# A change to a kernel

A Trainium2 kernel in raw Bass. Each change is traced through the code before it is run; then its result is given, and at the end why.

## The inputs

From the reference program:

~~~python
kernel_name = 'mk_seq_preln_d2_jaxref_r8_bd11f4'
~~~

The reference program's inputs, by name, type and shape:

~~~text
L0_attn_x: float32 [4, 256, 256]
L0_attn_Wqkv: float32 [256, 384]
L0_attn_bqkv: float32 [384]
L0_attn_Wout: float32 [256, 256]
L0_attn_bout: float32 [256]
L0_ffn_gate_w: float32 [32, 256]
L0_ffn_Wg: float32 [32, 256, 96]
L0_ffn_Wu: float32 [32, 256, 96]
L0_ffn_Wd: float32 [32, 96, 256]
L0_ffn_cWg: float32 [16, 256, 128]
L0_ffn_cWu: float32 [16, 256, 128]
L0_ffn_cWd: float32 [16, 128, 256]
L1_attn_w_in: float32 [256, 256]
L1_attn_b_in: float32 [256]
L1_attn_fm_in_w: float32 [1024, 256]
L1_attn_fm_conv_w: float32 [512, 4]
L1_attn_fm_conv_b: float32 [512]
L1_attn_fm_xproj_w: float32 [160, 512]
L1_attn_fm_dt_w: float32 [512, 128]
L1_attn_fm_dt_b: float32 [512]
L1_attn_fm_A_log: float32 [512, 16]
L1_attn_fm_D: float32 [512]
L1_attn_fm_out_w: float32 [256, 512]
L1_attn_bm_in_w: float32 [1024, 256]
L1_attn_bm_conv_w: float32 [512, 4]
L1_attn_bm_conv_b: float32 [512]
L1_attn_bm_xproj_w: float32 [160, 512]
L1_attn_bm_dt_w: float32 [512, 128]
L1_attn_bm_dt_b: float32 [512]
L1_attn_bm_A_log: float32 [512, 16]
L1_attn_bm_D: float32 [512]
L1_attn_bm_out_w: float32 [256, 512]
L1_attn_ln_g: float32 [256]
L1_attn_ln_b: float32 [256]
L1_attn_w_out: float32 [256, 256]
L1_attn_b_out: float32 [256]
L1_ffn_lut: float32 [16]
L1_ffn_gate_idx: int32 [688, 256]
L1_ffn_up_idx: int32 [688, 256]
L1_ffn_down_idx: int32 [256, 688]
~~~

## The kernel

This version passes the check below. Parts that the changes do not touch are left out, as marked.

~~~python
from contextlib import ExitStack
import numpy as np
import concourse.bass as bass
from concourse import mybir
ALU = mybir.AluOpType
ACT = mybir.ActivationFunctionType
AX = mybir.AxisListType
F32 = mybir.dt.float32
F32R = mybir.dt.float32r
U32 = mybir.dt.uint32
I32 = mybir.dt.int32
P = 128
D = 256
KC = D // P
NSEQ, SEQ = 4, 256
T = NSEQ * SEQ
NB = T // P
HALF = 512
NH = T // HALF
# ... lines 20 to 24 left out
NEXP, TOPK, INTER = 32, 4, 96
# ... lines 26 to 33 left out
DI, DS, DCONV, DTR = 512, 16, 4, 128
DB = DI // P
PADC = DCONV - 1
SEGC = SEQ + 2 * PADC
SEGS = SEQ + 1
FI = 688
FB = [(m * P, min(P, FI - m * P)) for m in range((FI + P - 1) // P)]
LUT = 16
LUTW = KC * FI * 2 + len(FB) * D
LCH = 860
assert MOE_K * LCH >= LUTW and 2 * MOE_IT == LUT
START = 5
class Core:
    def __init__(self, nc, ctx):
        self.nc, self.ctx, self.used, self.at, self.size = nc, ctx, [], {}, {}
    def sem(self, name):
        self.used.append(self.nc.alloc_semaphore(name=name))
        return self.used[-1]
    def counters(self, prefix, names, by):
        found = [self.sem(prefix + n) for n in names.split()]
        for s in found:
            by.sem_inc(s, START)
# ... lines 56 to 62 left out
    def sb(self, ctx, name, shape, dt=F32):
        made = ctx.enter_context(self.nc.sbuf_tensor(name, shape, dt))
        self.size[made.name] = 4 * int(np.prod(shape[1:]))
        self.at[made.name] = self.nc.sbuf_base - self.size[made.name]
        return made
    def over(self, name, shape, under, dt=F32, skip=0):
        assert skip + np.prod(shape[1:]) * 4 <= self.size[under.name] and self.size[under.name] % 32 == 0
        return self.nc.alloc_sbuf_tensor_at(name, shape, dt, offset=self.at[under.name] + skip)
    def sb_twice(self, ctx, name, shape, over, over_shape):
        under = self.sb(ctx, name, shape)
        size = 4 * int(np.prod(shape[1:]))
        assert size % 32 == 0 and np.prod(over_shape[1:]) <= np.prod(shape[1:])
        return under, self.nc.alloc_sbuf_tensor_at(over, over_shape, F32R, offset=self.nc.sbuf_base - size)
# ... lines 76 to 79 left out
def constants(c, g):
    nc = c.nc
    s_set, s_const = c.sem("s_set"), c.sem("s_const")
    with nc.Block() as block:
        @block.gpsimd
        def _(e):
            e.memset(g.ident[:, :], 0.0).then_inc(s_set, 1)
            e.memset(g.gmask[:, :], 1.0).then_inc(s_set, 1)
            e.iota(g.iota_e[:, :], [[1, NEXP]], base=0, channel_multiplier=0,
                   allow_small_or_imprecise_dtypes=True).then_inc(s_const, 1)
            e.iota(g.iota_l[:, :], [[1, LUT]], base=0, channel_multiplier=0,
                   allow_small_or_imprecise_dtypes=True).then_inc(s_const, 1)
            e.wait_ge(s_set, 2)
            e.affine_select(out=g.ident[:, :], in_=g.ident[:, :], compare_op=ALU.not_equal, fill=1.0,
                            base=0, pattern=[[-1, P]], channel_multiplier=1).then_inc(s_const, 1)
            e.affine_select(out=g.gmask[:, :], in_=g.gmask[:, :], compare_op=ALU.is_ge, fill=0.0,
                            base=0, pattern=[[-HD, 8]], channel_multiplier=1).then_inc(s_set, 1)
            e.wait_ge(s_set, 3)
            e.affine_select(out=g.gmask[:, :], in_=g.gmask[:, :], compare_op=ALU.is_ge, fill=0.0,
                            base=HD - 1, pattern=[[HD, 8]], channel_multiplier=-1).then_inc(s_const, 1)
            e.wait_ge(s_const, 4)
def layernorm(c, g, name, src, feat=None, hi=None, lo=None, loads=None, stats=None,
              beside=None, xn=None):
    nc = c.nc
    sem = lambda n: c.sem(f"{name}_{n}")
    s_stat, s_aggr, s_var, s_sd, s_r, s_xn, s_tp, s_ev, s_hi, s_lo = map(
        sem, "stat aggr var sd r xn tp ev hi lo".split())
    with ExitStack() as ctx:
# ... lines 108 to 115 left out
        with nc.Block() as block:
            @block.sync
            def _(e):
                if beside:
                    beside()
            @block.vector
            def _(e):
# ... lines 123 to 155 left out
            def _(e):
                e.wait_ge(s_var, 1)
                e.activation(sd, var, ACT.Sqrt).then_inc(s_sd, 1)
                for k in range(KC):
                    if k in vector_copies:
                        continue
                    e.wait_ge(s_tp, NB * (k + 1))
                    if hi is not None:
                        e.activation(hi[:, k, :], ps[:, k, :], ACT.Copy).then_inc(s_hi, 1)
                    else:
                        e.activation(feat[:, k, :], ps[:, k, :], ACT.Copy).then_inc(s_ev, 1)
                for k in range(KC) if hi is not None and feat is not None else ():
                    e.wait_ge(s_lo, k + 1)
                    e.activation(feat[:, k, :], ps[:, k, :], ACT.Copy).then_inc(s_ev, 1)
            @block.tensor
            def _(e):
                for k in range(KC):
                    for n in range(NB):
                        e.wait_ge(s_xn, n + 1)
                        e.transpose(ps[:, k, n * P:(n + 1) * P], xn[:, n, k * P:(k + 1) * P],
                                    g.ident[:, :]).then_inc(s_tp, 1)
def attention(c, g, wt, beside):
    nc = c.nc
    sem = c.sem
# ... lines 180 to 189 left out
    with ExitStack() as ctx:
# ... lines 191 to 194 left out
        with ExitStack() as pctx:
# ... lines 196 to 202 left out
            with nc.Block() as block:
                @block.sync
                def _(e):
                    beside()
                @block.tensor
                def _(e):
                    e.wait_ge(wt.at_in, wt.at_n)
                    def rows(ps, w):
                        for h in range(NH):
                            for k in range(KC):
                                mm = e.matmul(ps[:, h * HALF:(h + 1) * HALF], w[:, k, :],
                                              g.feat[:, k, h * HALF:(h + 1) * HALF], start=k == 0, stop=k == KC - 1)
                        return mm
                    rows(kps, wt.wk2).then_inc(s_k, 1)
                    for j in range(HJ):
                        if j >= 2:
                            e.wait_ge(s_ql, j - 1)
                        rows(qps[j % 2], wt.wq2[:, :, j * P:(j + 1) * P]).then_inc(s_q, 1)
                    for n in range(NB):
                        for k in range(KC):
                            mm = e.matmul(vps[:, n, :], g.feat[:, k, n * P:(n + 1) * P], wt.wv[:, k, :],
                                          start=k == 0, stop=k == KC - 1)
                    mm.then_inc(s_v, 1)
                @block.gpsimd
                def _(e):
                    e.tensor_tensor(m2[:, :], g.gmask[:, 0:GROUPS], g.gmask[:, GROUPS:], ALU.add).then_inc(s_km, 1)
                    e.wait_ge(wt.at_in, wt.at_n)
                    e.tensor_tensor(g.x[:, :, :], g.x[:, :, :],
                                    wt.bout[:, :].unsqueeze(1).broadcast_to([P, NB, D]), ALU.add).then_inc(s_xb, 1)
                @block.vector
                def _(e):
                    e.wait_ge(s_k, 1)
                    e.tensor_scalar(kf[:, :], kps[:, :], wt.bk[:, 0:1], 1.0 / HD, ALU.add, ALU.mult).then_inc(s_kf, 1)
                    e.wait_ge(s_kh, 1)
                    e.tensor_tensor(klf[:, :], kf[:, :], khf[:, :].bitcast(F32), ALU.subtract).then_inc(s_kl, 1)
                    e.wait_ge(s_kl, 1)
                    e.wait_ge(s_km, 1)
                    for i in range(GROUPS):
                        e.tensor_scalar(kl[:, i, :], klf[:, :], m2[:, i:i + 1], None, ALU.mult).then_inc(s_kd, 1)
                        e.wait_ge(s_qh, i + 1)
                        e.scalar_tensor_tensor(qs[KV:P, i, :], qps[i % 2][KV:P, :], wt.bq2[KV:P, i:i + 1],
                                               qs[KV:P, i, :].bitcast(F32), ALU.add, ALU.subtract).then_inc(s_ql, 1)
                    e.wait_ge(s_v, 1)
                    e.tensor_tensor(v[:, :, :], vps[:, :, :],
                                    wt.bv[:, :].unsqueeze(1).broadcast_to([P, NB, KV]), ALU.add).then_inc(s_ve, 1)
                @block.scalar
                def _(e):
                    e.wait_ge(s_kf, 1)
                    e.activation(khf[:, :], kf[:, :], ACT.Copy).then_inc(s_kh, 1)
                    e.wait_ge(s_km, 1)
                    for j in range(HJ):
                        e.wait_ge(s_q, j + 1)
                        e.activation(qs[:, j, :], qps[j % 2][:, :], ACT.Identity,
                                     bias=wt.bq2[:, j:j + 1]).then_inc(s_qh, 1)
                        e.wait_ge(s_kh, 1)
                        e.activation(kh[:, j, :], khf[:, :].bitcast(F32), ACT.Copy,
                                     scale=m2[:, j:j + 1]).then_inc(s_ke, 1)
# ... lines 260 to 289 left out
        with nc.Block() as block:
            @block.gpsimd
            def _(e):
# ... lines 293 to 312 left out
            def _(e):
# ... lines 314 to 362 left out
            def _(e):
# ... lines 364 to 390 left out
            def _(e):
# ... lines 392 to 418 left out
def routing(c, g, dram, wt, ex):
# ... lines 420 to 423 left out
    with ExitStack() as ctx:
# ... lines 425 to 430 left out
        xp = c.sb(ctx, "xp", [P, NB, NEXP])
# ... lines 432 to 438 left out
        with nc.Block() as block:
            @block.sync
            def _(e):
                e.dma_start(ex.wr[:, 0, :], dram["moe_w"][0, :, :]).then_inc(ex.s_w[0], 16)
                e.dma_start(ex.lut_i[:, 0:LUTW], dram["lut_idx"]).then_inc(ex.lut_in, 16)
                e.wait_ge(s_te, 1)
                e.dma_start(dram["cw"], ex.cwT[:, :]).then_inc(ex.cw_out, 16)
            @block.tensor
            def _(e):
# ... lines 448 to 467 left out
            def _(e):
# ... lines 469 to 512 left out
            def _(e):
                e.memset(mean[:, :], 1.0 / D).then_inc(s_1d, 1)
                for zero in (ex.ah[:, ex.ZA, :], ex.al[:, ex.ZA, :], ex.wh[:, ex.ZW, :], ex.wl[:, ex.ZW, :]):
                    e.memset(zero.bitcast(F32), 0.0).then_inc(ex.s_z, 1)
                e.memset(g.lutw[:, :], 0.0).then_inc(ex.s_z, 1)
                e.memset(g.lut_f[:, LUTW:], 0.0).then_inc(ex.s_z, 1)
            @block.scalar
            def _(e):
                e.wait_ge(wt.late_in, wt.late_n)
                for k in range(KC):
                    e.activation(gw[:, k, :], wt.w_out[:, k, :], ACT.Identity, scale=wt.ln[:, 0, k:k + 1]).then_inc(s_gw, 1)
                e.wait_ge(s_1d, 1)
                for k in range(KC):
                    e.activation(off[:, k, :], mean[:, :], ACT.Identity, scale=wt.ln[:, 1, k:k + 1]).then_inc(s_of, 1)
                ex.split_high(e, 0, 16)
                e.wait_ge(s_sh, 1)
                e.activation(xp[:, :, :], xp[:, :, :], ACT.Exp).then_inc(s_ex, 1)
# ... lines 530 to 536 left out
    ex.wh, ex.wl = (c.sb(ctx, n, [P, MOE_K, MOE_WN], F32R) for n in ("wh", "wl"))
    ex.ah, ex.al = (c.sb(ctx, n, [P, 3, T], F32R) for n in ("ah", "al"))
# ... lines 539 to 549 left out
def experts(c, g, dram, xh, xl, ex):
    nc = c.nc
    wr, wh, wl, ah, al, s_w, s_wh, s_wl = ex.wr, ex.wh, ex.wl, ex.ah, ex.al, ex.s_w, ex.s_wh, ex.s_wl
    ZA, ZW, split_high, split_low = ex.ZA, ex.ZW, ex.split_high, ex.split_low
    s_c = [c.sem(f"ex_c{k}") for k in range(MOE_K)]
    s_g, s_u, s_d = c.counters("ex_", "g u d", nc.tensor)
    s_tc, s_a, s_le, s_al = c.counters("ex_", "tc a le al", nc.vector)
    s_si, s_ah = c.counters("ex_", "si ah", nc.scalar)
    s_la, = c.counters("ex_", "la", nc.gpsimd)
    s_ye, s_yv, s_yt, s_yx, s_lf = map(c.sem, [f"ex_{n}" for n in "ye yv yt yx lf".split()])
    K, LAST = MOE_K, MOE_IT * MOE_K
    with ExitStack() as ctx:
        cwb = c.sb(ctx, "cwb", [P, 3, T])
        si = c.sb(ctx, "si", [P, 3, T])
# ... lines 564 to 570 left out
        with nc.Block() as block:
            @block.sync
            def _(e):
# ... lines 574 to 594 left out
            def _(e):
                with e.Fori(0, MOE_IT) as j:
                    for k in range(K):
                        n, s = j * K + k, ESLOT[k]
                        e.wait_ge(s_d, START + n)
                        split_high(e, (k + 1) % K, j * 16 + (16 if k < K - 1 else 32))
                        e.wait_ge(s_g, START + n + 1)
                        e.activation(gps[:, :], gps[:, :], ACT.Silu).then_inc(s_si, 1)
                        e.wait_ge(s_d, START + n + 1)
                        e.wait_ge(s_a, START + n + 1)
                        e.activation(ah[:, s, :], ups[:, :], ACT.Copy).then_inc(s_ah, 1)
                e.wait_ge(s_d, START + LAST + 2)
                e.activation(yT[:, 0, :], yps[:, 0, :], ACT.Copy).then_inc(s_ye, 1)
            @block.vector
            def _(e):
# ... lines 610 to 638 left out
            def _(e):
                with e.Fori(0, MOE_IT) as j:
                    for k in range(K):
                        n, s = j * K + k, ESLOT[k]
                        for q in range(2):
                            e.wait_ge(s_le, START + n * 2 + q + 1)
                            e.wait_ge(s_la, START + n * 2 + q)
                            part = g.lutw[:, k * LCH:(k + 1) * LCH]
                            e.tensor_tensor(part, part, lt[:, q, :], ALU.add).then_inc(s_la, 1)
            @block.tensor
            def _(e):
                def rows(ps, slot, part, sem):
                    for h in range(NH):
                        terms = [(w, x, q) for q in range(KC) for w, x in ((wh, xh), (wh, xl), (wl, xh))]
# ... lines 653 to 656 left out
                    mm.then_inc(sem, 1)
                def down(slot, wslot, first=False):
# ... lines 659 to 666 left out
                with e.Fori(0, MOE_IT) as j:
                    for k in range(K):
# ... lines 669 to 672 left out
                        e.wait_ge(s_al, START + n)
                        rows(ups, k, 1, s_u)
                        down(ESLOT[k - 1], (k - 1) % K)
                e.wait_ge(s_al, START + LAST)
# ... lines 677 to 687 left out
NHS = HALF // SEQ
PSTEP = 2 * DS
# ... lines 690 to 692 left out
UBUF, CBUF, PBUF, DABUF = 3, 3, 2, 3
LATE = 2
# ... lines 695 to 700 stand in the diff
        self.program, self.due = program, -1
    def advance(self, step):
        while self.due <= step:
            self.due = next(self.program, NEVER)
    def finish(self):
        self.advance(NEVER - 1)
# ... lines 707 to 724 left out
def mamba_weights(c, dram, dr, w):
# ... lines 726 to 731 left out
    e.dma_start(w.A[:, :, :], chunks("A_log")).then_inc(w.ready, 16)
# ... lines 733 to 735 left out
def in_weights(e, dram, dr, sc):
    e.dma_start(sc.win[:, :, :], dram[dr + "_in_wT"].rearrange("(k p) n -> p k n", p=P)).then_inc(sc.win_in, 16)
def dt_weights(e, dram, dr, sc):
    e.dma_start(sc.xp[:, :, :], dram[dr + "_xproj_wT"].rearrange("(k p) n -> p k n", p=P)).then_inc(sc.xp_in, 16)
    e.dma_start(sc.dtw[:, :], dram[dr + "_dt_wT"]).then_inc(sc.xp_in, 16)
def mamba(c, g, dram, wt, ws, acc, hh, hl, sc):
    nc = c.nc
# ... lines 743 to 749 stand in the diff
    s_rb, s_rc = ([sem(f"row_{n}{i}") for i in range(ROWS)] for n in "bc")
    s_da, s_ub, s_sc, s_hv, s_hp, s_av, s_ap, s_sk, s_g, s_om, s_oa = map(
        sem, "da ub sc hv hp av ap sk g om oa".split())
    xi, sz, dt, u, raw, e1 = sc.xi, sc.sz, sc.dt, sc.u, sc.raw, sc.e1
    RB, RC, uB, hS, hV, hP = sc.RB, sc.RC, sc.uB, sc.hS, sc.hV, sc.hP
    with ExitStack() as ctx:
        ya = [c.ps(ctx, f"ya{i}", [P, HALF]) for i in range(2)]
# ... lines 757 to 761 left out
        half_of = lambda seg: slice(seg % 2 * HALF, (seg % 2 + 1) * HALF)
        GZ = [[ya[0], ya[1], da[1], da[2]], [S0, S2, S0, S2], [S0, S1, S0, S1], [S0, S1, S0, S1]]
        def in_rows(e, k, m, to, done):
            terms = [(wp, x, q) for q in range(KC) for wp, x in ((sc.wh, hh), (sc.wh, hl), (sc.wl, hh))]
# ... lines 766 to 771 left out
        def x_tensor(e, k, m):
            if m:
                e.wait_ge(s_raw, DB * k + m)
            elif k:
                e.wait_ge(s_u, DB * (k - 1) + 2)
# ... lines 777 to 779 left out
        def conv_tensor(e, k, m):
# ... lines 781 to 783 left out
            elif k:
                e.wait_ge(s_u, DB * (k - 1) + 3)
# ... lines 786 to 991 left out
        def dt_scalar(e, k):
# ... lines 993 to 1023 left out
            if k > 1:
# ... lines 1025 to 1027 left out
                copy_z(e, k, 2)
                yield 63
# ... lines 1030 to 1035 stand in the diff
            if seg == 0:
                yield 32
# ... lines 1038 to 1046 left out
            if seg == 0:
# ... lines 1048 to 1057 left out
                in_weights(e, dram, "bm", sc)
                yield 39
# ... lines 1060 to 1065 stand in the diff
                e.wait_ge(s_wp, i + 1)
# ... lines 1067 to 1072 stand in the diff
                e.wait_ge(s_om, KC * k + m + 1)
                from_bank = LB[m] if k == NSEG - 1 else S2
                e.tensor_tensor(acc[:, m, half_of(k)], from_bank[:, :], acc[:, m, half_of(k)], ALU.add).then_inc(s_oa, 1)
        def softplus(e, k, d):
# ... lines 1077 to 1080 left out
            e.tensor_tensor(u[:, k % 2, d, :], DTB[d][:, :], xi[:, k % 2, d, :], ALU.mult).then_inc(s_u, 1)
        def dt_vector(e, k):
# ... lines 1083 to 1090 left out
            if k == 1:
                yield from split_vector(e)
        def side_vector(e, seg):
            if seg:
# ... lines 1095 to 1100 stand in the diff
                mamba_weights(c, dram, "bm", ws[1])
                rows = STEPS // 2
                row = lambda r, at: dram["bc"][at + r % DS:at + r % DS + 1, half_of(r // (SSTEP // 2))].broadcast_to([P, HALF])
                for i in range(rows + BEHIND):
                    if i < rows:
                        if i % (SSTEP // 2) == 0:
                            e.wait_ge(s_bc, 16 * (i // (SSTEP // 2) + 1))
                        if i >= ROWS:
                            e.wait_ge(s_ub, 2 * (i - ROWS) + 2)
                        e.dma_start(RB[:, i % ROWS, :], row(i, 0)).then_inc(s_rb[i % ROWS], 16)
                    r = i - BEHIND
                    if r >= 0:
                        if r >= ROWS:
                            e.wait_ge(s_hv, vector_steps(2 * (r - ROWS) + 2))
                            e.wait_ge(s_hp, pool_steps(2 * (r - ROWS) + 2))
                        e.dma_start(RC[:, r % ROWS, :], row(r, DS)).then_inc(s_rc[r % ROWS], 16)
            @block.gpsimd
            def _(e):
                e.tensor_tensor(g.x[:, :, :], g.x[:, :, :], wt.b_out[:, :].unsqueeze(1).broadcast_to([P, NB, D]),
                                ALU.add).then_inc(s_res, 1)
                e.memset(raw[:, :, :, 0:PADC], 0.0).then_inc(s_pad, 1)
                e.memset(raw[:, :, :, PADC + SEQ:], 0.0).then_inc(s_pad, 1)
                e.memset(sc.zero[:, :], 0.0).then_inc(s_pad, 1)
                e.wait_ge(ws[0].ready, ws[0].count)
                for m in range(DB):
                    for t in range(DCONV):
                        e.tensor_scalar(sc.dg[:, m, t, :], g.ident[:, :], ws[0].cvw[:, m, t:t + 1], None,
                                        ALU.mult).then_inc(s_dg, 1)
                for w in ws:
                    e.wait_ge(w.ready, w.count)
                    for d in range(DB):
                        e.tensor_scalar(w.dD[:, d, :], g.ident[:, :], w.Dv[:, d:d + 1], None,
                                        ALU.mult).then_inc(s_dd, 1)
                e.wait_ge(s_A, 2)
                for w in ws:
                    e.tensor_scalar(w.A[:, :, :], w.A[:, :, :], -1.0, None, ALU.mult).then_inc(s_A, 1)
                for n in range(STEPS + LATE):
                    if n < STEPS:
                        seg, pair, d, b, r, q = place(n)
                        if n % PSTEP < 2:
                            e.wait_ge(s_u, DB * seg + d + 1)
# ... lines 1142 to 1145 left out
                        e.tensor_tensor(uB[:, n % UBUF, :], u[:, seg % 2, d, :], RB[:, q, :],
                                        ALU.mult).then_inc(s_ub, 1)
# ... lines 1148 to 1157 left out
            def _(e):
# ... lines 1159 to 1205 left out
            def _(e):
# ... lines 1207 to 1211 left out
                def product(n):
# ... lines 1213 to 1217 left out
                    e.tensor_tensor(hV[:, k % CBUF, :], da[n % DABUF][:, :], RC[:, q, :], ALU.mult).then_inc(s_hv, 1)
                def gate(pair, b):
                    last, seg, d = (pair + 1) * PSTEP, pair // 2, 2 * (pair % 2) + b
                    e.wait_ge(s_av, vector_steps(last - 1 + b))
                    e.wait_ge(s_ap, pool_steps(last))
                    e.wait_ge(s_sz, seg) if seg else e.wait_ge(s_zc, DB)
                    e.tensor_tensor(sz[:, seg % 2, d, :], ya[b][:, :], sz[:, seg % 2, d, :], ALU.mult).then_inc(s_g, 1)
                for h in range(NH):
                    for m in range(KC):
                        e.wait_ge(s_hh, KC * h + m + 1)
                        hs = half_of(h)
                        e.tensor_tensor(hl[:, m, hs], acc[:, m, hs], hh[:, m, hs].bitcast(F32),
                                        ALU.subtract).then_inc(s_hl, 1)
# ... lines 1231 to 1234 left out
                for n in range(STEPS):
# ... lines 1236 to 1246 left out
                    if on_pool(n):
# ... lines 1248 to 1250 left out
                        e.tensor_tensor_scan(hS[:, k % 2, way], a[:, way], uB[:, n % UBUF, way], 0.0,
                                             ALU.mult, ALU.add).then_inc(s_sc, 1)
                    else:
                        e.tensor_tensor_scan(a[:, way], a[:, way], uB[:, n % UBUF, way], 0.0,
                                             ALU.mult, ALU.add).then_inc(s_sc, 1)
                    if n and not on_pool(n - 1):
                        product(n - 1)
# ... lines 1258 to 1265 stand in the diff
                def add(n, at, done):
                    return e.matmul(ya[n % 2][:, :], g.ident[:, :], at, start=False, stop=False,
                                    skip_group_check=True).then_inc(done, 1)
                for h in range(NH):
                    for m in range(KC):
                        for k in range(KC):
                            mm = e.matmul(INB[h][m][:, :], wt.w_in[:, k, m * P:(m + 1) * P], g.feat[:, k, half_of(h)],
# ... lines 1273 to 1276 left out
                e.wait_ge(s_h, KC * NH)
# ... lines 1278 to 1281 left out
                for pair in range(STEPS // PSTEP):
# ... lines 1283 to 1285 left out
                    e.wait_ge(s_dd, DB * (seg // 2 + 1))
                    begun = 0
                    for i, n in enumerate(summed(pair)):
                        if n % 2 == begun and begun < 2:
                            d = 2 * (pair % 2) + begun
                            if pair:
                                e.wait_ge(s_g, 2 * pair - 1 + begun)
# ... lines 1293 to 1301 left out
                            e.wait_ge(s_hv, k + 1)
                            add(n, hV[:, k % CBUF, :], s_av)
# ... lines 1304 to 1324 stand in the diff
        st, mv = c.sb(ctx, "fo_st", [P, 2, NB, 6]), c.sb(ctx, "fo_mv", [P, 2, NB, 2])
        va, ri, qq = (c.sb(ctx, n, [P, 2, NB]) for n in ("fo_va", "fo_ri", "fo_qq"))
        si, a = c.sb(ctx, "ff_si", [P, 2, HALF]), c.sb(ctx, "ff_a", [P, 2, HALF])
        ah, al = (c.sb(ctx, n, [P, M, T], F32R) for n in ("ff_ah", "ff_al"))
        pt = [c.ps(ctx, f"fo_t{h}", [P, HB, D]) for h in range(NH)]
        pz = [c.ps(ctx, f"fo_z{h}", [P, HB, D]) for h in range(NH)]
        flat = lambda ap: ap[:, :, :].rearrange("p n d -> p (n d)")
        turned = [flat(p).rearrange("p (k t) -> p k t", k=KC) for p in pt]
        gate_up = [[flat(p)[:, i * HALF:(i + 1) * HALF] for i in range(2)] for p in (pz[0], pt[0])]
        down = [pz[1], pt[1]]
        blocks = lambda h: slice(h * HB, (h + 1) * HB)
        half_of = lambda h: slice(h * HALF, (h + 1) * HALF)
        with nc.Block() as block:
            @block.tensor
            def _(e):
                def turn(h):
                    for k in range(KC):
                        for n in range(HB):
                            e.wait_ge(s_xn, h * HB + n + 1)
                            mm = e.transpose(turned[h][:, k, n * P:(n + 1) * P], xn[:, h * HB + n, k * P:(k + 1) * P],
                                             g.ident[:, :])
                        mm.then_inc(s_tp, 1)
                def gates(i):
                    h, m = tables[i]
                    o, r = FB[m]
                    if m == 0:
# ... lines 1351 to 1368 stand in the diff
                                for m in some:
                                    if n == 0:
                                        e.wait_ge(s_al, h * M + m + 1)
                                    r = FB[m][1]
                                    at = slice((h * HB + n) * P, (h * HB + n + 1) * P)
                                    for i, (x, w) in enumerate(((ah, dh), (ah, dl), (al, dh))):
                                        mm = e.matmul(down[h][:, n, :], x[0:r, m, at], w[0:r, m, :],
                                                      start=m + i == 0, stop=m == M - 1 and i == 2)
                                if odd and m == M - 1:
                                    mm.then_inc(s_y, 1)
# ... lines 1379 to 1398 left out
            def _(e):
                def variance(l, h, count, done):
# ... lines 1401 to 1403 left out
                    e.wait_ge(s_ag, done * HB)
                    e.tensor_scalar(va[:, l, blocks(h)], mv[:, l, blocks(h), 1], EPS, None, ALU.add).then_inc(s_va, 1)
                def inverse(l, h, count):
                    v, r, q = (x[:, l, blocks(h)] for x in (va, ri, qq))
                    e.wait_ge(s_r, count)
                    e.tensor_tensor(q, r, r, ALU.mult).then_inc(s_nw, 1)
                    e.wait_ge(s_nw, 4 * count - 3)
                    e.tensor_tensor(q, q, v, ALU.mult).then_inc(s_nw, 1)
                    e.wait_ge(s_nw, 4 * count - 2)
                    e.tensor_scalar(q, q, -0.5, 1.5, ALU.mult, ALU.add).then_inc(s_nw, 1)
                    e.wait_ge(s_nw, 4 * count - 1)
                    e.tensor_tensor(r, r, q, ALU.mult).then_inc(s_nw, 1)
                    e.wait_ge(s_nw, 4 * count)
                def sums_stats(h):
                    e.wait_ge(s_t, h + 1)
                    for n in range(HB):
                        e.bn_stats(st[:, 0, h * HB + n, :], pt[h][:, n, :]).then_inc(s_bs, 1)
                def output(h):
                    e.wait_ge(s_z, h + 1)
                    for n in range(HB):
                        b = h * HB + n
                        e.scalar_tensor_tensor(g.x[:, b, :], pz[h][:, n, :], ri[:, 0, b:b + 1], g.x[:, b, :],
                                               ALU.mult, ALU.add).then_inc(s_x, 1)
                        e.wait_ge(s_x, b + 1)
                        e.bn_stats(st[:, 1, b, :], g.x[:, b, :]).then_inc(s_bs, 1)
                def normal(h):
                    for b in range(h * HB, (h + 1) * HB):
                        e.tensor_scalar(xn[:, b, :], g.x[:, b, :], mv[:, 1, b, 0:1], ri[:, 1, b:b + 1],
                                        ALU.subtract, ALU.mult).then_inc(s_xn, 1)
                def low_x(h):
                    for k in range(KC):
                        e.wait_ge(s_hi, h * KC + k + 1)
# ... lines 1436 to 1448 stand in the diff
                    e.wait_ge(s_ah, i + 1)
                    e.tensor_tensor(al[0:r, m, half_of(h)], a[0:r, i % 2, :], ah[0:r, m, half_of(h)].bitcast(F32),
                                    ALU.subtract).then_inc(s_al, 1)
                def result(h):
                    for n in range(HB):
                        b = h * HB + n
                        e.wait_ge(s_y, b // 2 + 1)
                        e.tensor_tensor(g.x[:, b, :], down[h][:, n, :], g.x[:, b, :], ALU.add).then_inc(s_xo, 1)
# ... lines 1457 to 1474 left out
                for i in range(2, len(tables)):
# ... lines 1476 to 1479 left out
                    if i == M + 3:
                        result(0)
                low(len(tables) - 1)
# ... lines 1483 to 1490 stand in the diff
                    e.activation(r, v, ACT.Ln).then_inc(s_ln, 1)
                    e.wait_ge(s_ln, count)
                    e.activation(r, r, ACT.Exp, scale=-0.5).then_inc(s_r, 1)
                def high_x(h):
                    for k in range(KC):
# ... lines 1496 to 1519 stand in the diff
                e.preload_act_table_set("natural_log_exp_and_others")
                inverse(1, 1, 4)
                for i in range(2, len(tables)):
                    silu(i)
                    high(i - 1)
# ... lines 1525 to 1535 stand in the diff
                    e.wait_ge(s_xo, n + 1)
                    e.dma_start(out[n * P:(n + 1) * P, :], g.x[:, n, :]).then_inc(s_o, 16)
                e.wait_ge(s_o, NB * 16)
class Shared:
    pass
def build(nc, dram, out):
    with ExitStack() as ctx:
# ... lines 1543 to 1546 left out
        g.lutw = c.sb(ctx, "lutw", [P, MOE_K * LCH])
# ... lines 1548 to 1554 left out
        wt = Shared()
        chunks = lambda name: dram[name].rearrange("(k p) n -> p k n", p=P)
        wt.gate, wt.w_in, wt.w_out = (c.sb(ctx, n, [P, KC, w]) for n, w in
                                      (("gate", NEXP), ("w_in", D), ("w_out", D)))
        wt.b_in, wt.b_out = c.sb(ctx, "b_in", [P, KC]), c.sb(ctx, "b_out", [P, D])
        wt.ln = c.sb(ctx, "ln_gb", [P, 2, KC])
        s_x = [c.kept(f"x_in{q}") for q in range(NB // 2)]
        g.stats = c.sb(ctx, "x_stats", [P, NB, 6])
        wt.at_in, wt.late_in = c.kept("at_in"), c.kept("late_in")
        at = ctx.enter_context(ExitStack())
        wt.wq2, wt.wk2, wt.wv = (c.sb(at, n, [P, KC, w]) for n, w in (
            ("wq2", HJ * P), ("wk2", P), ("wv", KV)))
        wt.wout = c.sb(at, "wout", [P, HJ, D])
        wt.bq2, wt.bk, wt.bv, wt.bout = (c.sb(at, n, [P, w]) for n, w in (
            ("bq2", HJ), ("bk", 1), ("bv", KV), ("bout", D)))
# ... lines 1570 to 1583 left out
        def later_loads():
            e, s = nc.sync, wt.late_in
            e.dma_start(wt.gate[:, :, :], chunks("gate_wT")).then_inc(s, 16)
# ... lines 1587 to 1598 left out
        with ExitStack() as moe:
            g.lut_f = c.sb(moe, "lut_f", [P, MOE_K * LCH])
            xh = c.sb(moe, "xh", [P, KC, T], F32R)
            xl = c.sb(moe, "xl", [P, KC, T], F32R)
            layernorm(c, g, "ln2", g.x, g.feat, hi=xh, lo=xl, stats=g.stats)
            ex = expert_buffers(c, moe)
            ex.lut_i = g.lut_f.bitcast(I32)
            routing(c, g, dram, wt, ex)
# ... lines 1607 to 1612 stand in the diff
                w.A, w.Dv = c.sb(mm, dr + "_A", [P, DB, DS]), c.sb(mm, dr + "_Dv", [P, DB])
# ... lines 1614 to 1628 stand in the diff
            def first_weights():
                in_weights(nc.sync, dram, "fm", sc)
                mamba_weights(c, dram, "fm", wf)
                dt_weights(nc.sync, dram, "fm", sc)
            layernorm(c, g, "ln3", g.x, g.feat, xn=c.over("ln3_xn", [P, NB, D], sc.u), beside=first_weights)
# ... lines 1634 to 1640 stand in the diff
    from concourse.bass_utils import run_bass_kernel_spmd
    f = {k: np.asarray(v) for k, v in inputs.items()}
    def columns(v):
        return v.reshape(-1, P).T
    def by_hidden(gate, up, down, count):
        rows = count * P
        flat = [w.transpose(1, 0, 2).reshape(KC, P, count, P).transpose(2, 1, 0, 3).reshape(count, P, KC * P)
                for w in (gate, up)]
        return np.concatenate(flat + [down.reshape(rows, D).reshape(count, P, D)], axis=2)
    large = by_hidden(f["L0_ffn_Wg"], f["L0_ffn_Wu"], f["L0_ffn_Wd"], EB).reshape(MOE_IT, 3, P, MOE_WN)
    small = by_hidden(f["L0_ffn_cWg"], f["L0_ffn_cWu"], f["L0_ffn_cWd"], NCH).reshape(MOE_IT, 2, P, MOE_WN)
    moe = np.concatenate([large, small], axis=1).reshape(MOE_IT * MOE_K, P, MOE_WN)
    moe = np.concatenate([moe, moe[:1]], axis=0)
    def twice(w):
        return np.repeat(w.reshape(len(w), -1, 1, KV), 2, axis=2).reshape(len(w), -1)
    wqkv, bqkv = f["L0_attn_Wqkv"], f["L0_attn_bqkv"].reshape(1, -1)
    def table_rows(idx):
        return idx.T.reshape(KC, P, FI).transpose(1, 0, 2).reshape(P, KC * FI)
    wout = np.zeros((GROUPS, 2, HD, HJ, D), f["L0_attn_Wout"].dtype)
    wout[:, 0] = f["L0_attn_Wout"].reshape(HJ, GROUPS, HD, D).transpose(1, 2, 0, 3)
    down = np.zeros((len(FB) * P, D), f["L1_ffn_down_idx"].dtype)
    down[:FI] = f["L1_ffn_down_idx"].T
    down = down.reshape(len(FB), P, D).transpose(1, 0, 2).reshape(P, len(FB) * D)
    arrays = {
        "x": f["L0_attn_x"].reshape(T, D), "wq2": twice(wqkv[:, :D]), "wk2": twice(wqkv[:, D:D + KV]),
        "wv": wqkv[:, D + KV:], "bq2": columns(twice(bqkv[:, :D]).ravel()), "bk2": columns(twice(bqkv[:, D:D + KV]).ravel()),
        "bv": bqkv[:, D + KV:],
        "wout4": wout.reshape(P, HJ, D), "bout": f["L0_attn_bout"].reshape(1, D), "gate_wT": f["L0_ffn_gate_w"].T,
        "moe_w": moe, "lut": f["L1_ffn_lut"].reshape(1, LUT),
        "lut_idx": np.concatenate([table_rows(f["L1_ffn_gate_idx"]), table_rows(f["L1_ffn_up_idx"]), down], axis=1),
        "w_inT": f["L1_attn_w_in"].T, "b_in": columns(f["L1_attn_b_in"]),
        "ln_g": columns(f["L1_attn_ln_g"]), "ln_b": columns(f["L1_attn_ln_b"]),
        "w_outT": f["L1_attn_w_out"].T, "b_out": f["L1_attn_b_out"].reshape(1, D),
    }
    for dr in ("fm", "bm"):
        n = f"L1_attn_{dr}_"
# ... lines 1677 to 1690 left out
~~~

## The check

Each version is built for the chip and then run in the instruction-level simulator with its race detector on. The run must end, and the outputs must be finite and agree with the reference within bounds. A version can fail by a data race, a semaphore race, a deadlock, NaN or inf, wrong values, a read of memory that it has not written, or a refusal by the build. The simulator fills memory that was never written with NaN and refuses most reads of bytes that still belong to an earlier tile.

## Change 1, to the kernel above

~~~diff
--- before.py
+++ after.py
@@ -695,6 +695,7 @@
 GATE_AT = 1
 BEHIND = 2
 NEVER = 10 ** 6
+LPARTS = [slice(i * LUTW // 8, (i + 1) * LUTW // 8) for i in range(8)]
 WPARTS = [slice(i * D, (i + 1) * D) for i in range(2 * DI // D)]
 class Side:
     def __init__(self, program):
@@ -743,7 +744,7 @@
     sem = lambda n: c.sem("mb_" + n)
     by_seq = lambda ap: ap.rearrange("p (b s) -> p b s", s=SEQ)
     s_in, s_h, s_hh, s_hl, s_wp, s_wh, s_wl = map(sem, "in h hh hl wp wh wl".split())
-    s_pad, s_A, s_dd, s_dg, s_res = map(sem, "pad A dd dg res".split())
+    s_pad, s_A, s_dd, s_dg, s_res, s_lh, s_ll = map(sem, "pad A dd dg res lh ll".split())
     s_x, s_raw, s_c, s_cv, s_z, s_zc, s_xi, s_sz = map(sem, "x raw c cv z zc xi sz".split())
     s_xb, s_bcc, s_bc, s_xl, s_lr, s_dm, s_ab, s_e1, s_ln, s_mx, s_dt, s_dtc, s_u = map(
         sem, "xb bcc bc xl lr dm ab e1 ln mx dt dtc u".split())
@@ -1030,6 +1031,10 @@
                 copy_z(e, k, 3)
             if k == 1:
                 yield from split_scalar(e)
+        def table_scalar(e):
+            for i, p in enumerate(LPARTS):
+                yield 34 + 2 * i
+                e.activation(sc.lh[:, p], g.lutw[:, p], ACT.Copy).then_inc(s_lh, 1)
         def side_scalar(e, seg):
             if seg < NSEG - 1:
                 yield from project_scalar(e, seg + 1)
@@ -1060,6 +1065,8 @@
                 diagonals(e, 3)
             if seg < NSEG - 1:
                 yield from dt_scalar(e, seg + 1)
+            else:
+                yield from table_scalar(e)
         def split_vector(e):
             for i, p in enumerate(WPARTS):
                 yield 59 + 2 * i
@@ -1067,6 +1074,10 @@
                 e.wait_ge(s_wh, len(WPARTS) + i + 1)
                 e.tensor_tensor(sc.wl[:, :, p], S0[:, :].rearrange("p (k n) -> p k n", k=KC),
                                 sc.wh[:, :, p].bitcast(F32), ALU.subtract).then_inc(s_wl, 1)
+        def table_vector(e, i):
+            e.wait_ge(s_lh, i + 1)
+            p = LPARTS[i]
+            e.tensor_tensor(sc.ll[:, p], g.lutw[:, p], sc.lh[:, p].bitcast(F32), ALU.subtract).then_inc(s_ll, 1)
         def out_vector(e, k, t0):
             for m in range(KC):
                 yield t0 + DB * m
@@ -1095,6 +1106,9 @@
                 yield from out_vector(e, seg - 1, 32)
             if seg < NSEG - 1:
                 yield from dt_vector(e, seg + 1)
+            else:
+                yield 56
+                table_vector(e, 0)
         with nc.Block() as block:
             @block.sync
             def _(e):
@@ -1258,8 +1272,12 @@
                     side.advance(n % SSTEP)
                 side.finish()
                 product(STEPS - 1)
+                for i in range(1, 4):
+                    table_vector(e, i)
                 gate(STEPS // PSTEP - 1, 0)
                 gate(STEPS // PSTEP - 1, 1)
+                for i in range(4, len(LPARTS)):
+                    table_vector(e, i)
                 Side(out_vector(e, NSEG - 1, 0)).finish()
             @block.tensor
             def _(e):
@@ -1304,21 +1322,19 @@
                         side.advance(pair % 2 * PSTEP + i)
                     if pair % 2:
                         side.finish()
-def finish(c, g, out, wt, acc):
+def finish(c, g, out, wt, acc, lh, ll):
     nc = c.nc
     sem = lambda n: c.sem("fo_" + n)
     s_t, s_z, s_bs, s_ag, s_va, s_ln, s_r, s_nw, s_x, s_xn, s_tp, s_hi, s_lo = map(
         sem, "t z bs ag va ln r nw x xn tp hi lo".split())
-    s_lh, s_ll, s_g, s_u, s_si, s_a, s_ah, s_al, s_y, s_xo, s_o = map(
-        sem, "lh ll g u si a ah al y xo o".split())
-    M, HB = len(FB), NB // NH
+    s_g, s_u, s_si, s_a, s_ah, s_al, s_y, s_xo, s_o = map(sem, "g u si a ah al y xo o".split())
+    M, HB, UP = len(FB), NB // NH, P // 2
     tables = [(h, m) for h in range(NH) for m in range(M)]
     parts = [slice(0, KC * FI), slice(KC * FI, 2 * KC * FI), slice(2 * KC * FI, LUTW)]
     def views(w):
         return (w[:, parts[0]].rearrange("p (k n) -> p k n", k=KC), w[:, parts[1]].rearrange("p (k n) -> p k n", k=KC),
                 w[:, parts[2]].rearrange("p (m n) -> p m n", m=M))
     with ExitStack() as ctx:
-        lh, ll = (c.sb(ctx, n, [P, LUTW], F32R) for n in ("lut_h", "lut_l"))
         (gh, uh, dh), (gl, ul, dl) = views(lh), views(ll)
         xh, xl = (c.sb(ctx, n, [P, KC, T], F32R) for n in ("ff_xh", "ff_xl"))
         xn = c.sb(ctx, "ff_xn", [P, NB, D])
@@ -1351,18 +1367,23 @@
                         e.wait_ge(s_lo, KC * (h + 1))
                     if i >= 2:
                         e.wait_ge(s_a, i - 1)
+                    if m == M - 1:
+                        terms = [(w, x, k) for w, x in ((lh, xh), (lh, xl), (ll, xh)) for k in range(KC)]
+                        for t, (w, x, k) in enumerate(terms):
+                            both = w[:, k * FI + o:(2 * KC + k) * FI + o].rearrange("p (s n) -> p s n", s=2)[:, :, 0:UP]
+                            mm = e.matmul(gate_up[i % 2][0][:, :], both, x[:, k, half_of(h)], start=t == 0,
+                                          stop=t == len(terms) - 1)
+                        mm.then_inc(s_g, 1)
+                        return
                     for j, (wh, wl, sem) in enumerate(((gh, gl, s_g), (uh, ul, s_u))):
                         terms = [(w, x, k) for w, x in ((wh, xh), (wh, xl), (wl, xh)) for k in range(KC)]
                         for t, (w, x, k) in enumerate(terms):
-                            if i == 0 and t == 2 * KC:
-                                e.wait_ge(s_ll, j + 1)
                             mm = e.matmul(gate_up[i % 2][j][0:r, :], w[:, k, o:o + r], x[:, k, half_of(h)],
                                           start=t == 0, stop=t == len(terms) - 1)
                         mm.then_inc(sem, 1)
                 def down_half(h):
                     if h == 0:
                         e.wait_ge(s_x, NB)
-                        e.wait_ge(s_ll, len(parts))
                     for odd in range(2):
                         for some in (range(M - 1), range(M - 1, M)):
                             for n in range(odd, HB, 2):
@@ -1436,13 +1457,17 @@
                         e.tensor_tensor(xl[:, k, half_of(h)], turned[h][:, k, :], xh[:, k, half_of(h)].bitcast(F32),
                                         ALU.subtract).then_inc(s_lo, 1)
                 def act(i):
-                    r = FB[tables[i][1]][1]
+                    h, m = tables[i]
+                    r = FB[m][1]
                     e.wait_ge(s_si, i + 1)
-                    e.wait_ge(s_u, i + 1)
                     if i >= 2:
                         e.wait_ge(s_al, i - 1)
-                    e.tensor_tensor(a[0:r, i % 2, :], gate_up[i % 2][1][0:r, :], si[0:r, i % 2, :],
-                                    ALU.mult).then_inc(s_a, 1)
+                    if m == M - 1:
+                        up, by = gate_up[i % 2][0][UP:UP + r, :], si[UP:UP + r, i % 2, :]
+                    else:
+                        e.wait_ge(s_u, i + 1 - h)
+                        up, by = gate_up[i % 2][1][0:r, :], si[0:r, i % 2, :]
+                    e.tensor_tensor(a[0:r, i % 2, :], up, by, ALU.mult).then_inc(s_a, 1)
                 def low(i):
                     h, m = tables[i]
                     r = FB[m][1]
@@ -1483,8 +1508,6 @@
                 result(1)
             @block.scalar
             def _(e):
-                def table_high(i):
-                    e.activation(lh[:, parts[i]], g.lutw[:, parts[i]], ACT.Copy).then_inc(s_lh, 1)
                 def inverse(l, h, count):
                     v, r = va[:, l, blocks(h)], ri[:, l, blocks(h)]
                     e.wait_ge(s_va, count)
@@ -1496,24 +1519,22 @@
                         e.wait_ge(s_tp, h * KC + k + 1)
                         e.activation(xh[:, k, half_of(h)], turned[h][:, k, :], ACT.Copy).then_inc(s_hi, 1)
                 def silu(i):
-                    r = FB[tables[i][1]][1]
+                    m = tables[i][1]
+                    r, at = FB[m][1], UP if m == M - 1 else 0
                     e.wait_ge(s_g, i + 1)
                     if i >= 2:
                         e.wait_ge(s_a, i - 1)
-                    e.activation(si[0:r, i % 2, :], gate_up[i % 2][0][0:r, :], ACT.Silu).then_inc(s_si, 1)
+                    e.activation(si[at:at + r, i % 2, :], gate_up[i % 2][0][0:r, :], ACT.Silu).then_inc(s_si, 1)
                 def high(i):
                     h, m = tables[i]
                     r = FB[m][1]
                     e.wait_ge(s_a, i + 1)
                     e.activation(ah[0:r, m, half_of(h)], a[0:r, i % 2, :], ACT.Copy).then_inc(s_ah, 1)
                 e.preload_act_table_set("natural_log_exp_and_others")
-                table_high(0)
                 inverse(0, 0, 1)
-                table_high(1)
                 inverse(1, 0, 2)
                 inverse(0, 1, 3)
                 high_x(0)
-                table_high(2)
                 silu(0)
                 silu(1)
                 high(0)
@@ -1525,11 +1546,6 @@
                     if i == 3:
                         high_x(1)
                 high(len(tables) - 1)
-            @block.gpsimd
-            def _(e):
-                for i, p in enumerate(parts):
-                    e.wait_ge(s_lh, i + 1)
-                    e.tensor_tensor(ll[:, p], g.lutw[:, p], lh[:, p].bitcast(F32), ALU.subtract).then_inc(s_ll, 1)
             @block.sync
             def _(e):
                 for n in range(NB):
@@ -1607,6 +1623,8 @@
             experts(c, g, dram, xh, xl, ex)
         c.recycle()
         acc = c.sb(ctx, "acc", [P, KC, T])
+        place_of_table = c.sb(ctx, "lut_hl", [P, 2 * LUTW])
+        lh, ll = (c.over(n, [P, LUTW], place_of_table, F32R, skip=4 * i * LUTW) for i, n in enumerate(("lut_h", "lut_l")))
         with ExitStack() as mm:
             wf, wb, sc = Shared(), Shared(), Shared()
             for w, dr in ((wf, "fm"), (wb, "bm")):
@@ -1614,15 +1632,23 @@
                 w.cvw, w.cvb = c.sb(mm, dr + "_cvw", [P, DB, DCONV]), c.sb(mm, dr + "_cvb", [P, DB])
                 w.dtb = c.sb(mm, dr + "_dtb", [P, DB])
                 w.out, w.dD = c.sb(mm, dr + "_w_o", [P, DB, D]), c.sb(mm, dr + "_dD", [P, DB, P])
-            sc.wh = c.sb(mm, "wh_in", [P, KC, 2 * DI], F32R)
-            sc.win, sc.wl = c.sb_twice(mm, "win", [P, KC, 2 * DI], "wl_in", [P, KC, 2 * DI])
-            sc.xp, sc.dtw = c.sb(mm, "wxp", [P, DB, DTR + 2 * DS]), c.sb(mm, "wdt", [P, DI])
-            sc.dg = c.sb(mm, "conv_diag", [P, DB, DCONV, P])
+            at = 0
+            def in_place(name, shape, dt=F32):
+                nonlocal at
+                at += 4 * int(np.prod(shape[1:]))
+                return c.over(name, shape, place_of_table, dt, skip=at - 4 * int(np.prod(shape[1:])))
+            sc.wh = in_place("wh_in", [P, KC, 2 * DI], F32R)
+            sc.wl = c.over("wl_in", [P, KC, 2 * DI], place_of_table, F32R, skip=at)
+            sc.win = in_place("win", [P, KC, 2 * DI])
+            sc.xp, sc.dtw = in_place("wxp", [P, DB, DTR + 2 * DS]), in_place("wdt", [P, DI])
+            sc.dg = in_place("conv_diag", [P, DB, DCONV, P])
+            sc.raw = in_place("raw", [P, 2, NHS, SEQ + 2 * PADC])
+            sc.lh, sc.ll = lh, ll
             sc.win_in, sc.xp_in = c.kept("win_in"), c.kept("xp_in")
             sc.xi, sc.sz, sc.dt, sc.u = (c.sb(mm, n, [P, 2, DB, HALF]) for n in ("xi", "sz", "dt", "u"))
             sc.RB, sc.RC = c.sb(mm, "rows_B", [P, ROWS, HALF]), c.sb(mm, "rows_C", [P, ROWS, HALF])
             sc.uB, sc.hV, sc.hP = (c.sb(mm, n, [P, w, HALF]) for n, w in (("uB", UBUF), ("hV", CBUF), ("hP", PBUF)))
-            sc.raw, sc.dtr = c.sb(mm, "raw", [P, 2, NHS, SEQ + 2 * PADC]), c.sb(mm, "dtr", [P, HALF])
+            sc.dtr = c.sb(mm, "dtr", [P, HALF])
             sc.zero = c.sb(mm, "zero", [P, NHS])
             sc.hS, sc.e1 = c.over("hS", [P, 2, HALF], g.feat), c.over("e1", [P, 2, HALF], g.feat, skip=8 * HALF)
             sc.bcr = c.over("bcr", [2 * DS, HALF], g.feat, skip=12 * HALF)
@@ -1634,7 +1660,7 @@
             with ExitStack() as banks:
                 hh, hl = (c.sb(banks, n, [P, KC, T], F32R) for n in ("hh", "hl"))
                 mamba(c, g, dram, wt, [wf, wb], acc, hh, hl, sc)
-        finish(c, g, out, wt, acc)
+        finish(c, g, out, wt, acc, lh, ll)
 def kernel(**inputs):
     import numpy as np
     import concourse.bacc as bacc
~~~

### Trace

1. The diff in order:
- `LPARTS`: eight slices of the table width.
- `s_lh`, `s_ll` move from finish to mamba.
- `table_scalar`: eight ScalarE copies from `g.lutw` into `sc.lh`, in the last segment.
- `table_vector`: VectorE subtractions into `sc.ll`, called once at step 56, three times after the last product and four times after the gates.
- finish: takes `lh, ll`; loses `table_high`, the gpsimd block and the `s_ll` waits. For the last row block it does gate and up in one matmul group, with up at partition 64.
- build: one `lut_hl` tensor holds the table halves, and under them `wh_in`, `wl_in`/`win`, `wxp`, `wdt`, `conv_diag` and `raw`.

2. Sizes. FI = 688, so `FB` has 6 entries, the last (640, 48). LUTW = 2·688·2 + 6·256 = 4288. One half is 17152 bytes and `lut_hl` is 34304, a multiple of 32. `lut_h` is at 0..17152 and `lut_l` at 17152..34304, so the assert in `over` holds exactly.

3. `in_place` offsets: wh 0..8192; `wl` and `win` both 8192..16384 (`wl` is placed while `at` is 8192); xp 2560 bytes to 18944; dtw 2048 to 20992; dg 8192 to 29184; raw 2·2·262·4 = 4192 to 33376. That is below 34304. `nonlocal at` binds build's own `at`, which held an ExitStack; its `c.sb(at, ...)` generators were already unpacked, and `ctx` still holds the stack.

4. Space. The old six buffers took 33376 bytes, so mamba grows by 928. A partial sum: x, feat and lutw 33600; ident, masks, iotas 736; gate, w_in, w_out, biases, ln, stats about 5632; acc 8192; lut_hl 34304; both weight sets about 13120; xi, sz, dt, u 65536; uB, hV, hP 16384; dtr and zero 2080; hh, hl 16384. This gives about 195968, plus 4096·ROWS. `ROWS` and several allocations are left out. With ROWS = 4 it would be 212352 against about 212,800 usable, which is close. The total cannot be completed, so this remains a risk. Finish held the same 34304 bytes before.

5. Does `lh` overwrite weights still in use? Part 0 covers bytes 0..2144 (wh), part 7 bytes 15008..17152 (wl and the start of xp). It runs in segment 3 because `if seg < NSEG - 1` sends earlier segments to `dt_scalar(e, seg + 1)`. Projection, convolution and dt of segment 3 belong to segment 2's side program. `copy_z(e, k, 2)`, `yield 63`, `copy_z(e, k, 3)` puts even the last z copy before `table_scalar` on ScalarE. Those copies read products of wh and wl, and the Trainium skill page on TensorE states that matmuls start and complete in program order. The waits inside `copy_z` are not printed; the last product it consumes must have finished for the copy to be right.

6. The next suspect is `ll`. Part 0 covers 17152..19296 (xp, dtw); dg meets parts 1 to 5; raw at 29184..33376 meets parts 5 to 7. All readers of xp, dtw, dg and raw are TensorE work for segment 3's inputs. VectorE has already consumed dt of that segment in `softplus` and u before step 56, and by parts 4 to 7 `gate` has waited on `s_av` and `s_ap` for TensorE's last sums. Pads and convolution inputs in raw reached VectorE through those same TensorE results. The backward weights' DMAs are issued in segment 0 or before it and were consumed long before.

7. Can the new waits block? `table_scalar` has none. Its steps are 34, 36, ..., 48, all before 64, giving `s_lh` 1 to 8. `table_vector(0)` at step 56 needs 1; parts 1 to 3 need 2 to 4; parts 4 to 7 need 5 to 8. ScalarE's last side step depends on VectorE steps no later than about 48, and VectorE waits at 56, so no cycle appears. Each semaphore has one incrementing engine.

8. Finish drops `s_ll` and `s_lh`. Who orders the writes before its matmuls? The mamba block ends first. VectorE waits for `s_lh` 8, so the ScalarE half is complete before the last `ll` write. After all `ll` writes, VectorE runs `out_vector`, whose addition into `acc` is its last instruction and is read by the next block; it sits later on the same queue, and `out_vector` waits for `s_om` too. The block boundary that carries `acc` therefore carries `ll`. `g.lutw` is only read here.

9. Joined matmul, i = 5, k = 1: the slice is 1328..4080, length 2752, in bounds. Split by s = 2, the halves are 1376 = KC·FI apart, so half 0 starts at gate chunk k, column 640, and half 1 at up chunk k, column 640. 64 columns each: 48 wanted, 16 from the following chunk. For up, k = 1 they reach 2704..2768, running 16 into the down table, which is written and finite. Output rows: 0..47 gate, 64..111 up, the rest unread. The stationary operand is [P, 2, 64], 128 columns, with partitions from dim 0 only. The three terms are wh·xh, wh·xl, wl·xh as before. Legality of a two-level stationary pattern in this builder is not printed, but engine operands take several element steps.

10. Silu for the last block reads PSUM partitions 0..47 and writes `si[64:112]`. Both starts are on 32-boundaries and 48 rows fit from 64. `act` reads PSUM 64..111 and `si` 64..111 and writes `a[0:48]`: one PSUM input, inputs on the same quadrant. Every row read was just written.

11. Counts. `s_u` gets no increment at i = 5 and 11. For i = 0..4 the wait is i+1. For i = 6, h = 1, it is 6: five from the first half plus one. For i = 10 it is 10, the total. `s_g` still rises once per i. `act(5)` reads gate bank 0 after `s_si` 6, so ScalarE has left that bank; `gates(7)` waits for `s_a` 6 before writing it. Reuse of `si` is guarded by `s_a`, of `a` by `s_al`.

12. The dropped `s_ll` wait in `down_half` is covered by step 8, and `s_al` remains. No printed name still uses finish's old semaphores.

13. Forecast: no fault follows from the printed lines. The riskiest access is `lh` over `wh_in`/`wl_in` in segment 3, closed by `copy_z(e, k, 3)` standing ahead of `table_scalar` on ScalarE. The remaining doubts are the 928 extra bytes and the two-level stationary operand. A pass is expected.

Verdict before the run: it passes the check (chance of passing: 80 in 100).

### Result

The version was refused by the build.

~~~text
AssertionError: matmul: the stationary operand (lhsT) lowers to [[4288, 128], [1376, 2], [1, 64]], which must be a [K, M] pattern with exactly one free dimension (got 3 dims including the partition dim); slice or rearrange lhsT so its free dims merge (the compiler back end: "RHS AP can only have one free dimension")
  line 1663, in build: finish(c, g, out, wt, acc, lh, ll)
  line 1354, in finish: @block.tensor
  line 1413, in _: gates(i)
  line 1374, in gates: mm = e.matmul(gate_up[i % 2][0][:, :], both, x[:, k, half_of(h)], start=t == 0,
~~~

## Trying a fix

Step 9 met this fault and left it open as the unprinted "legality of a two-level stationary pattern"; step 13 kept it as a doubt. In the message, 4288 is LUTW, 1376 is KC * FI and [1, 64] is UP columns: `both` has two free dimensions where one is allowed. A repair needs mergeable columns that still bring up to partition 64. Columns `o - UP:o + r` of the up table do that.

~~~diff
--- before.py
+++ after.py
@@ -1369,9 +1369,9 @@
                         e.wait_ge(s_a, i - 1)
                     if m == M - 1:
-                        terms = [(w, x, k) for w, x in ((lh, xh), (lh, xl), (ll, xh)) for k in range(KC)]
-                        for t, (w, x, k) in enumerate(terms):
-                            both = w[:, k * FI + o:(2 * KC + k) * FI + o].rearrange("p (s n) -> p s n", s=2)[:, :, 0:UP]
-                            mm = e.matmul(gate_up[i % 2][0][:, :], both, x[:, k, half_of(h)], start=t == 0,
-                                          stop=t == len(terms) - 1)
+                        for wh, wl, low in ((uh, ul, UP), (gh, gl, 0)):
+                            terms = [(w, x, k) for w, x in ((wh, xh), (wh, xl), (wl, xh)) for k in range(KC)]
+                            for t, (w, x, k) in enumerate(terms):
+                                mm = e.matmul(gate_up[i % 2][0][0:low + r, :], w[:, k, o - low:o + r],
+                                              x[:, k, half_of(h)], start=t == 0, stop=t == len(terms) - 1)
                         mm.then_inc(s_g, 1)
                         return
~~~

Both stationary slices now have one free dimension, 112 and 48 columns. The up group ends before the gate group starts, and the latter writes only rows 0 to 47, so rows 64 to 111 keep up and rows 0 to 47 become gate. `s_g` still rises once, after both. The space total is unchanged. What remains is a fault hidden behind the build stop, most likely in the early table writes or the partition shifts. A pass is likely. Chance of passing: 82 in 100.

The patched version passed the check.

The run confirms that slices with one free dimension satisfy the build and that the rest of the change passes the check; the patched version was not run on a chip. The patch cures the fault. It gives up the joint matmul group: the last block again takes twelve matmuls per half instead of six. The shared bank, the single `s_g` increment and the dropped `s_u` increment stay. No other printed stationary operand has two free dimensions.

## Why change 1 failed

The deciding rule is that a matmul's stationary operand must be a [K, M] pattern whose free dimensions merge into one. It comes from the build's message, which quotes the compiler back end. Before the change, the last block used `w[:, k, o:o + r]` for gate and for up in turn, as the other blocks do, and that is one contiguous run of columns.

On a chip. The build refuses this version, so no program exists and nothing reaches a chip.

The trace in hindsight. Step 9 worked out the pattern correctly and named its legality as not printed, but then closed the doubt with "engine operands take several element steps". That general layout of an operand was assumed to hold for the stationary one. The printed code showed reason to stop: the stationary operands around it, such as `w[:, k, o:o + r]` and `wt.w_in[:, k, m * P:(m + 1) * P]`, are single contiguous runs, and this one was of a new kind.

Step 8 rests on the block boundary. It takes the later place of `out_vector` on VectorE's queue, together with the block boundary, as proof that the `ll` writes are complete; no printed line waits on `s_ll`. The patched version leaves this arrangement and passed.

The step 7 bound "no later than about 48" rests partly on left-out lines; the printed yields of `out_vector` give only 32 and 36. Step 4's doubt about mamba's 928 bytes is settled, since the build got as far as `finish`.

To carry over. When a change joins two weight slices into one stationary operand, write out its lowered [step, count] list and require one free dimension after merging: two unit-step runs merge only if the step between them equals the run length.
